# A change to a kernel

A Trainium2 kernel in raw Bass. Each change is traced through the code before it is run; then its result is given, and at the end why.

## The inputs

The reference program's inputs, by name, type and shape:

~~~text
x: float32 [1, 64, 256, 256]
L0_conv_pair: float32 [1, 256, 256, 128]
L0_conv_Wq: float32 [256, 256]
L0_conv_bq: float32 [256]
L0_conv_Wk: float32 [256, 256]
L0_conv_bk: float32 [256]
L0_conv_Wv: float32 [256, 256]
L0_conv_bv: float32 [256]
L0_conv_Wpb: float32 [128, 8]
L0_conv_bpb: float32 [8]
L0_conv_Wo: float32 [256, 256]
L0_conv_bo: float32 [256]
L0_conv_gamma: float32 [256]
L0_conv_beta: float32 [256]
L1_conv_z: float32 [1, 256, 33]
L1_conv_Xw1: float32 [33, 64]
L1_conv_Xb1: float32 [64]
L1_conv_Xw2: float32 [64, 64]
L1_conv_Xb2: float32 [64]
L1_conv_Xw3: float32 [64, 64]
L1_conv_Xb3: float32 [64]
L1_conv_Xwo: float32 [64, 64]
L1_conv_Xfreq: float32 [1, 64]
L1_conv_Yw1: float32 [33, 64]
L1_conv_Yb1: float32 [64]
L1_conv_Yw2: float32 [64, 64]
L1_conv_Yb2: float32 [64]
L1_conv_Yw3: float32 [64, 64]
L1_conv_Yb3: float32 [64]
L1_conv_Ywo: float32 [64, 64]
L1_conv_Yfreq: float32 [1, 64]
L1_conv_bias: float32 [64]
L2_conv_z: float32 [1, 256, 33]
L2_conv_Xw1: float32 [33, 64]
L2_conv_Xb1: float32 [64]
L2_conv_Xw2: float32 [64, 64]
L2_conv_Xb2: float32 [64]
L2_conv_Xw3: float32 [64, 64]
L2_conv_Xb3: float32 [64]
L2_conv_Xwo: float32 [64, 64]
L2_conv_Xfreq: float32 [1, 64]
L2_conv_Yw1: float32 [33, 64]
L2_conv_Yb1: float32 [64]
L2_conv_Yw2: float32 [64, 64]
L2_conv_Yb2: float32 [64]
L2_conv_Yw3: float32 [64, 64]
L2_conv_Yb3: float32 [64]
L2_conv_Ywo: float32 [64, 64]
L2_conv_Yfreq: float32 [1, 64]
L2_conv_bias: float32 [64]
L3_conv_z: float32 [1, 256, 33]
L3_conv_Xw1: float32 [33, 64]
L3_conv_Xb1: float32 [64]
L3_conv_Xw2: float32 [64, 64]
L3_conv_Xb2: float32 [64]
L3_conv_Xw3: float32 [64, 64]
L3_conv_Xb3: float32 [64]
L3_conv_Xwo: float32 [64, 64]
L3_conv_Xfreq: float32 [1, 64]
L3_conv_Yw1: float32 [33, 64]
L3_conv_Yb1: float32 [64]
L3_conv_Yw2: float32 [64, 64]
L3_conv_Yb2: float32 [64]
L3_conv_Yw3: float32 [64, 64]
L3_conv_Yb3: float32 [64]
L3_conv_Ywo: float32 [64, 64]
L3_conv_Yfreq: float32 [1, 64]
L3_conv_bias: float32 [64]
~~~

## The kernel

This version passes the check below.

~~~python
import math
from contextlib import ExitStack
import concourse.bass as bass
from concourse import mybir
import numpy as np
L = 256
D = 256
P = 128
B = L // P
H = 8
HD = D // H
Q = H // 4
C_PAIR = 128
LAYERS = 3
HALF = 64
PAD = L + P
LN_EPS = 1e-5
ROUND = 1.5 * 2.0 ** 23
TWO_PI = (6.28125, 0.0019350051879882812, 3.019916e-07)
PI_BELOW = 3.1415925
CHUNK = 8 * L
CHUNKS = L * L // CHUNK
CHUNK_J = CHUNK // P
BUFFERS = 4
def build(nc, x, xT, pairT, w, wpb, bpb, bcol, brow, zT, w1, w2, fbias, decay, ident, cbias, out):
    fp32 = mybir.dt.float32
    f32r = mybir.dt.float32r
    ALU = mybir.AluOpType
    ACT = mybir.ActivationFunctionType
    N = x.shape[0]
    SCALE = 1.0 / math.sqrt(HD)
    filters_dram = nc.dram_tensor("filters_dram", (LAYERS, P, PAD), fp32, kind="Internal").ap()
    with ExitStack() as ctx:
        def sb(name, shape, dtype=fp32):
            return ctx.enter_context(nc.sbuf_tensor(name, shape, dtype))
        def bank(name):
            return ctx.enter_context(nc.psum_tensor(name, [P, 512], fp32))
        def sem(name):
            return ctx.enter_context(nc.semaphore(name))
        W = sb("W", [P, 4, B, D])
        WS = sb("WS", [P, 4, 2, B, D], f32r)
        wpb_sb = sb("wpb_sb", [P, 32])
        bpb_sb = sb("bpb_sb", [P, 1])
        bcol_sb = sb("bcol_sb", [P, 3, Q])
        bq_scaled = sb("bq_scaled", [P, Q])
        brow_sb = sb("brow_sb", [P, 3, D])
        ident_sb = sb("ident_sb", [P, P])
        cbias_sb = sb("cbias_sb", [P, LAYERS, N])
        minus_half = sb("minus_half", [P, B])
        zT_sb = sb("zT_sb", [P, LAYERS, L])
        w1_sb = sb("w1_sb", [P, LAYERS, HALF])
        w2_sb = sb("w2_sb", [P, 3, LAYERS, HALF])
        fbias_sb = sb("fbias_sb", [P, LAYERS, 4])
        decay_sb = sb("decay_sb", [P, L])
        arg = sb("arg", [P, LAYERS, L])
        turns = sb("turns", [P, LAYERS, L])
        hid = sb("hid", [P, LAYERS, L])
        taps = sb("taps", [P, LAYERS, PAD])
        pair_sb = [sb(f"pair_sb{u}", [P, CHUNK]) for u in range(BUFFERS)]
        pb_stage = sb("pb_stage", [P, 2, 512])
        PB = sb("PB", [P, H, B, L])
        XT = sb("XT", [P, B, L])
        XR = sb("XR", [P, B, D])
        XTS = sb("XTS", [P, 2, B, L], f32r)
        QKS = sb("QKS", [P, 4, Q, L], f32r)
        STACK = sb("STACK", [P, 4, 2, Q, L], f32r)
        V = sb("V", [P, B, D])
        PR = sb("PR", [P, H, B, L])
        PT = sb("PT", [P, H, B, L])
        exp_first = sb("exp_first", [P, 1])
        neg_max = sb("neg_max", [P, H, B])
        row_sum = sb("row_sum", [P, H, B])
        inv_sum = sb("inv_sum", [P, H, B])
        AO = sb("AO", [P, 2, Q, L], f32r)
        Y = sb("Y", [P, B, D])
        stats = sb("stats", [P, B, 6])
        mean_var = sb("mean_var", [P, B, 2])
        var_eps = sb("var_eps", [P, B])
        rstd = sb("rstd", [P, B])
        X1 = sb("X1", [P, B, D])
        X = sb("X", [P, B, D])
        U = sb("U", [P, L])
        US = sb("US", [P, 2, L], f32r)
        OUT = sb("OUT", [P, B, D])
        TP = sb("TP", [P, LAYERS, 2, L])
        TYS = sb("TYS", [P, LAYERS, 2, L], f32r)
        TXS = sb("TXS", [P, LAYERS, 2, L], f32r)
        XS = sb("XS", [P, 2, D], f32r)
        S_bank = [bank("S_bank0"), bank("S_bank1")]
        T_bank = [bank("T_bank0"), bank("T_bank1")]
        A_bank = [bank("A_bank0"), bank("A_bank1")]
        C_bank = [bank("C_bank0"), bank("C_bank1")]
        TURN_BANKS = (A_bank[1], C_bank[1])
        ident_loaded = sem("ident_loaded")
        const_loaded = sem("const_loaded")
        brow_loaded = sem("brow_loaded")
        filt_loaded = sem("filt_loaded")
        wpb_loaded = sem("wpb_loaded")
        const_made = sem("const_made")
        ws_ready = sem("ws_ready")
        bq_ready = sem("bq_ready")
        wq_scaled = sem("wq_scaled")
        filt_mm = sem("filt_mm")
        filt_step = sem("filt_step")
        filt_sin = sem("filt_sin")
        filt_stored = sem("filt_stored")
        pair_loaded = [sem(f"pair_loaded{u}") for u in range(BUFFERS)]
        pb_mm = sem("pb_mm")
        pb_copied = sem("pb_copied")
        pb_turned = sem("pb_turned")
        pb_ready = sem("pb_ready")
        xt_loaded = sem("xt_loaded")
        xr_loaded = sem("xr_loaded")
        toep_loaded = [sem(f"toep_loaded{l}") for l in range(LAYERS)]
        out_stored = sem("out_stored")
        q_done, q_ready = sem("q_done"), sem("q_ready")
        k_done, k_ready = sem("k_done"), sem("k_ready")
        v_done, v_ready = sem("v_done"), sem("v_ready")
        xts_ready = sem("xts_ready")
        qks_step = sem("qks_step")
        stack_loaded = [sem(f"stack_loaded{c}") for c in range(4)]
        s_done = sem("s_done")
        max_done = sem("max_done")
        exp_done = sem("exp_done")
        inv_done = sem("inv_done")
        norm_done = sem("norm_done")
        t_done = sem("t_done")
        pt_even, pt_odd = sem("pt_even"), sem("pt_odd")
        av_done = sem("av_done")
        ao_high, ao_low = sem("ao_high"), sem("ao_low")
        wo_done = sem("wo_done")
        xr_biased = sem("xr_biased")
        res_done = sem("res_done")
        ln_step = sem("ln_step")
        rstd_ready = sem("rstd_ready")
        x1_ready = sem("x1_ready")
        c_done = sem("c_done")
        u_ready, u_low = sem("u_ready"), sem("u_low")
        tys_step = [sem(f"tys_step{l}") for l in range(LAYERS)]
        txs_step = [sem(f"txs_step{l}") for l in range(LAYERS)]
        x_ready = sem("x_ready")
        xs_high, xs_low = sem("xs_high"), sem("xs_low")
        dve_idle, pool_idle = sem("dve_idle"), sem("pool_idle")
        def exists(channel):
            return not isinstance(channel, int) or 0 <= channel < N
        def begins(channel, first):
            return exists(channel) and not (isinstance(channel, int) and channel < first)
        def begins(channel, first):
            return exists(channel) and not (isinstance(channel, int) and channel < first)
        def over_channels(eng, step, ahead, behind):
            for n in range(-ahead, behind + 1):
                step(n)
            with eng.Fori(behind + 1, N - ahead) as n:
                step(n)
            for n in range(N - ahead, N + behind):
                step(n)
        def wait(eng, s, value):
            if not (isinstance(value, int) and value <= 0):
                eng.wait_ge(s, value)
        def wait_apart(eng, s, value, idle):
            if not (isinstance(value, int) and value <= 0):
                eng.wait_ge(s, value)
                eng.sem_inc(idle, 1)
        def split_product(psum, high, low, block1, tiles, tile1, low_sem, low_value, signal):
            def wide(m, lhs, tp, start=False, stop=False):
                return nc.tensor.matmul(psum[:, m * L:(m + 1) * L], lhs[:, m * P:(m + 1) * P],
                                        tiles[:, tp, ::-1], start=start, stop=stop)
            for m in range(B):
                wide(m, high, 0, start=True)
                wide(m, high, 1)
                nc.tensor.matmul(psum[:, m * L + P:(m + 1) * L], block1[:, m * P:(m + 1) * P],
                                 tile1[:, :P - 1:-1], start=False, stop=False)
                if m == 0:
                    nc.tensor.wait_ge(low_sem, low_value)
                last = wide(m, low, 0, stop=True)
            last.then_inc(signal, 1)
        PARTS = ((1, 0), (0, 1), (0, 0))
        def project_T(psum, which, signal):
            for m in range(Q):
                for i, (wp, xp) in enumerate(PARTS):
                    for k in range(B):
                        last = nc.tensor.matmul(psum[:, m * L:(m + 1) * L], WS[:, which, wp, k, m * P:(m + 1) * P],
                                                XTS[:, xp, k, :], start=(i + k == 0),
                                                stop=(i + k == len(PARTS) + B - 2))
            last.then_inc(signal, 1)
        def stack(eng, k, c):
            wait(eng, s_done, 8 * (k - 1) + (2 * c + 2))
            eng.wait_ge(qks_step, 4 * k + 4)
            for g, parts in enumerate((slice(0, 3, 2), slice(1, 3, 1), slice(0, 4, 3), slice(1, 4, 2))):
                eng.dma_start(STACK[32 * g:32 * g + 32, c, :, :, :].bitcast(fp32),
                              QKS[32 * c:32 * c + 32, parts, :, :].bitcast(fp32)).then_inc(stack_loaded[c], 16)
        def load_toeplitz(eng, n, layer):
            src = bass.AP(tensor=filters_dram.tensor, offset=filters_dram.offset + n * PAD + layer * P * PAD,
                          ap=[[1, P], [HALF * PAD, 2], [1, L]])
            eng.dma_start(TP[:, layer, :, :], src).then_inc(toep_loaded[layer], 16)
        block = ctx.enter_context(nc.Block())
        @block.sync
        def _(sp):
            def load_pair(u, chunk):
                sp.dma_start(pair_sb[u][:, :], pairT[:, chunk * CHUNK:(chunk + 1) * CHUNK])\
                    .then_inc(pair_loaded[u], 16)
            def load_xt(n):
                sp.dma_start(XT[:, :, :], xT[bass.ds(n, 1), :, :].rearrange("a (k p) l -> p (a k) l", p=P))\
                    .then_inc(xt_loaded, 16)
            def load_x(n):
                sp.dma_start(XR[:, :, :], x[bass.ds(n, 1), :, :].rearrange("a (b p) d -> p (a b) d", p=P))\
                    .then_inc(xr_loaded, 16)
            for dst, src in ((zT_sb, zT), (w1_sb, w1), (w2_sb, w2), (fbias_sb, fbias), (decay_sb, decay)):
                sp.dma_start(dst[tuple(slice(None) for _ in src.shape)], src).then_inc(filt_loaded, 16)
            for dst, src in ((wpb_sb, wpb), (bpb_sb, bpb)):
                sp.dma_start(dst[:, :], src).then_inc(wpb_loaded, 16)
            sp.dma_start(ident_sb[:, :], ident).then_inc(ident_loaded, 16)
            def next_pair(chunk):
                wait(sp, pb_mm, chunk - BUFFERS + 1)
                load_pair(chunk % BUFFERS, chunk)
            for chunk in range(0, BUFFERS):
                next_pair(chunk)
            for which in range(4):
                sp.dma_start(W[:, which, :, :], w[which].rearrange("(k p) d -> p k d", p=P)).then_inc(const_loaded, 16)
                next_pair(BUFFERS + which)
            for dst, src in ((bcol_sb, bcol), (cbias_sb, cbias)):
                sp.dma_start(dst[tuple(slice(None) for _ in src.shape)], src).then_inc(const_loaded, 16)
            load_xt(0)
            for chunk in range(BUFFERS + 4, CHUNKS):
                next_pair(chunk)
                if chunk == 12:
                    load_x(0)
                    sp.dma_start(brow_sb[:, :, :], bass.AP(tensor=brow.tensor, offset=brow.offset,
                                                           ap=[[0, P], [D, 3], [1, D]])).then_inc(brow_loaded, 16)
                if chunk == 20:
                    sp.wait_ge(xts_ready, 2)
                    load_xt(1)
                if chunk == CHUNKS - 4:
                    stack(sp, 0, 0)
                if chunk == CHUNKS - 2:
                    stack(sp, 0, 1)
            stack(sp, 0, 2)
            stack(sp, 0, 3)
            sp.wait_ge(filt_stored, 16 * LAYERS)
            for layer in range(LAYERS):
                load_toeplitz(sp, 0, layer)
            def next_xt(n):
                sp.wait_ge(xts_ready, 2 * n)
                load_xt(n)
            def next_toeplitz(m, layer):
                sp.wait_ge(c_done, 6 * (m - 1) + (2 * layer + 2))
                load_toeplitz(sp, m, layer)
            def next_x(n):
                sp.wait_ge(res_done, n)
                load_x(n)
            def next_stack(n, c):
                stack(sp, n, c)
            def store(m):
                if not exists(m):
                    return
                sp.wait_ge(x_ready, 3 * m + 3)
                sp.dma_start(out[bass.ds(m, 1), :, :].rearrange("a (b p) d -> p (a b) d", p=P),
                             OUT[:, :, :]).then_inc(out_stored, 16)
            def step(n):
                if begins(n - 4, 1):
                    next_toeplitz(n - 4, 0)
                if begins(n - 1, 2):
                    next_xt(n - 1)
                if begins(n - 2, 1):
                    next_stack(n - 2, 0)
                if begins(n - 2, 1):
                    next_stack(n - 2, 1)
                if begins(n - 2, 1):
                    next_stack(n - 2, 2)
                if begins(n - 4, 1):
                    next_toeplitz(n - 4, 1)
                if begins(n - 2, 1):
                    next_stack(n - 2, 3)
                if begins(n - 3, 1):
                    next_x(n - 3)
                if begins(n - 4, 1):
                    next_toeplitz(n - 4, 2)
                store(n - 5)
            over_channels(sp, step, -1, 5)
            sp.wait_ge(out_stored, 16 * N)
        @block.tensor
        def _(pe):
            def filter_layer(stage):
                if stage:
                    pe.wait_ge(filt_sin, stage)
                for layer in range(LAYERS):
                    dst = S_bank[layer // 2][:, (layer % 2) * L:(layer % 2 + 1) * L]
                    for s in range(2):
                        rows = slice(HALF * s, HALF * (s + 1))
                        lhs = w1_sb[rows, layer, :] if stage == 0 else w2_sb[rows, stage - 1, layer, :]
                        rhs = zT_sb[rows, layer, :] if stage == 0 else hid[rows, layer, :]
                        last = nc.tensor.matmul(dst[rows, :], lhs, rhs, start=True, stop=True)
                last.then_inc(filt_mm, 1)
            def pair_bias(chunk):
                pe.wait_ge(pair_loaded[chunk % BUFFERS], 16 * (chunk // BUFFERS) + 16)
                wait(pe, pb_copied, chunk - 1)
                for c in range(4):
                    last = nc.tensor.matmul(T_bank[chunk % 2][32 * c:32 * c + 32, :], wpb_sb[:, :],
                                            pair_sb[chunk % BUFFERS][:, 512 * c:512 * (c + 1)], start=True, stop=True)
                last.then_inc(pb_mm, 1)
            def turn_bias(chunk):
                if chunk < 0:
                    return
                pe.wait_ge(pb_copied, chunk + 1)
                wait(pe, pb_ready, chunk - 1)
                for t in range(4):
                    last = nc.tensor.transpose(TURN_BANKS[chunk % 2][:, t * P:(t + 1) * P],
                                               pb_stage[:, chunk % 2, t * P:(t + 1) * P], ident_sb[:, :])
                last.then_inc(pb_turned, 1)
            def pair_chunks(first, last):
                for chunk in range(first, last):
                    pair_bias(chunk)
                    turn_bias(chunk - 1)
            pe.wait_ge(filt_loaded, 16 * 5)
            filter_layer(0)
            pe.wait_ge(wpb_loaded, 32)
            pe.wait_ge(ident_loaded, 16)
            pair_chunks(0, 2)
            filter_layer(1)
            pair_chunks(2, 7)
            filter_layer(2)
            pair_chunks(7, 12)
            filter_layer(3)
            pair_chunks(12, 18)
            pe.wait_ge(xts_ready, 2)
            pe.wait_ge(ws_ready, 2)
            project_T(C_bank[0], 0, q_done)
            project_T(A_bank[0], 1, k_done)
            def scores(n, h):
                if not exists(n):
                    return
                if h % 2 == 0:
                    pe.wait_ge(stack_loaded[h // 2], 64 * n + 64)
                if isinstance(n, int) and n == 0 and h == 0:
                    pe.wait_ge(filt_step, 1 + 3 * 9 + LAYERS)
                wait(pe, max_done, 16 * n + (2 * h - 2))
                for b in range(B):
                    last = nc.tensor.matmul(S_bank[h % 2][:, b * L:(b + 1) * L],
                                            STACK[:, h // 2, 0, h % 2, b * P:(b + 1) * P],
                                            STACK[:, h // 2, 1, h % 2, :], start=True, stop=True)
                last.then_inc(s_done, 1)
            def values(n):
                if not exists(n):
                    return
                pe.wait_ge(qks_step, 4 * n + 4)
                for t in range(B):
                    for i, (wp, xp) in enumerate(PARTS):
                        for k in range(B):
                            last = nc.tensor.matmul(A_bank[0][:, t * D:(t + 1) * D],
                                                    XTS[:, xp, k, t * P:(t + 1) * P], WS[:, 2, wp, k, :],
                                                    start=(i + k == 0), stop=(i + k == len(PARTS) + B - 2))
                last.then_inc(v_done, 1)
            def transposes(n, h):
                if not exists(n):
                    return
                pe.wait_ge(norm_done, 16 * n + (2 * h + 2))
                wait(pe, (pt_even, pt_odd)[h % 2], 4 * n + h // 2)
                for b in range(B):
                    for j in range(B):
                        last = nc.tensor.transpose(T_bank[h % 2][:, j * L + b * P:j * L + (b + 1) * P],
                                                   PR[:, h, b, j * P:(j + 1) * P], ident_sb[:, :])
                last.then_inc(t_done, 1)
            def attend(n):
                if not exists(n):
                    return
                pe.wait_ge(pt_even, 4 * n + 4)
                pe.wait_ge(pt_odd, 4 * n + 4)
                pe.wait_ge(v_ready, n + 1)
                wait(pe, res_done, n)
                for q in range(Q):
                    for j in range(B):
                        for c in range(4):
                            h = 4 * q + c
                            last = nc.tensor.matmul(A_bank[1][32 * c:32 * c + 32, q * L:(q + 1) * L],
                                                    V[:, j, HD * h:HD * (h + 1)], PT[:, h, j, :],
                                                    start=(j == 0), stop=(j == B - 1))
                last.then_inc(av_done, 1)
            def project_out(n):
                if not exists(n):
                    return
                pe.wait_ge(ao_low, 2 * n + 2)
                for b in range(B):
                    for i, (wp, ap) in enumerate(PARTS):
                        for k in range(Q):
                            last = nc.tensor.matmul(A_bank[1][:, b * D:(b + 1) * D],
                                                    AO[:, ap, k, b * P:(b + 1) * P], WS[:, 3, wp, k, :],
                                                    start=(i + k == 0), stop=(i + k == len(PARTS) + Q - 2))
                last.then_inc(wo_done, 1)
            def next_q(k):
                if not exists(k):
                    return
                pe.wait_ge(xts_ready, 2 * k + 2)
                wait(pe, u_low, 3 * (k - 3) + 1)
                project_T(C_bank[0], 0, q_done)
            def next_k(k):
                if not exists(k):
                    return
                pe.wait_ge(v_ready, k)
                project_T(A_bank[0], 1, k_done)
            def conv(m, layer, side):
                if not exists(m):
                    return
                if side == 0:
                    pe.wait_ge(toep_loaded[layer], 16 * m + 16)
                    if layer == 0:
                        pe.wait_ge(x1_ready, 2 * m + 2)
                        wait(pe, u_low, 3 * m)
                    else:
                        pe.wait_ge(x_ready, 3 * m + layer)
                    if layer == 1:
                        last_q = 4 * m + 14
                        pe.wait_ge(qks_step, min(last_q, 4 * N) if isinstance(m, int) else last_q)
                    pe.wait_ge(xs_high, 3 * m + (layer + 1))
                    pe.wait_ge(txs_step[layer], 2 * m + 2)
                    split_product(C_bank[0], XS[:, 0, :], XS[:, 1, :], (X if layer else X1)[:, 1, :],
                                  TXS[:, layer, :, :], TP[:, layer, 0, :], xs_low, 3 * m + (layer + 1), c_done)
                else:
                    pe.wait_ge(u_ready, 3 * m + (layer + 1))
                    if layer == 0:
                        wait(pe, x_ready, 3 * m)
                    pe.wait_ge(tys_step[layer], 2 * m + 2)
                    split_product(C_bank[1], US[:, 0, :], US[:, 1, :], U,
                                  TYS[:, layer, :, :], TP[:, layer, 1, :], u_low, 3 * m + (layer + 1), c_done)
            pair_chunks(18, 19)
            values(0)
            pair_chunks(19, 21)
            next_q(1)
            pair_chunks(21, CHUNKS)
            turn_bias(CHUNKS - 1)
            def step(n):
                conv(n - 3, 0, 0)
                scores(n - 1, 2)
                scores(n - 1, 3)
                attend(n - 2)
                scores(n - 1, 4)
                scores(n - 1, 5)
                conv(n - 3, 0, 1)
                if begins(n, 2):
                    next_q(n)
                if begins(n, 1):
                    next_k(n)
                scores(n - 1, 6)
                transposes(n - 1, 0)
                transposes(n - 1, 1)
                scores(n - 1, 7)
                conv(n - 3, 1, 0)
                project_out(n - 2)
                conv(n - 3, 1, 1)
                transposes(n - 1, 2)
                transposes(n - 1, 3)
                if begins(n, 1):
                    values(n)
                transposes(n - 1, 4)
                transposes(n - 1, 5)
                conv(n - 3, 2, 0)
                transposes(n - 1, 6)
                transposes(n - 1, 7)
                scores(n, 0)
                scores(n, 1)
                conv(n - 3, 2, 1)
            over_channels(pe, step, 0, 3)
        @block.scalar
        def _(act):
            def sine(stage):
                act.wait_ge(filt_step, 1 + 9 * (stage + 1))
                nc.scalar.activation(hid[:, :, :], arg[:, :, :], ACT.Sin).then_inc(filt_sin, 1)
            def pair_bias(chunk):
                act.wait_ge(pb_mm, chunk + 1)
                nc.scalar.activation(pb_stage[:, chunk % 2, :], T_bank[chunk % 2][:, :], ACT.Identity,
                                     bias=bpb_sb[:, 0:1]).then_inc(pb_copied, 1)
            def turned(chunk):
                if chunk < 0:
                    return
                act.wait_ge(pb_turned, chunk + 1)
                b, j = divmod(chunk * CHUNK_J, L)
                nc.scalar.copy(PB[:, :, b, j:j + CHUNK_J].rearrange("p h (c t) -> p t c h", c=4),
                               TURN_BANKS[chunk % 2][:, :].rearrange("p (t c e) -> p t c e", t=4, c=4)[:, :, :, 0:H])\
                    .then_inc(pb_ready, 1)
            def pair_chunks(first, last):
                for chunk in range(first, last):
                    pair_bias(chunk)
                    turned(chunk - 1)
            act.wait_ge(wpb_loaded, 32)
            sine(0)
            pair_chunks(0, 5)
            sine(1)
            pair_chunks(5, 10)
            sine(2)
            pair_chunks(10, 14)
            act.wait_ge(filt_step, 1 + 3 * 9 + LAYERS)
            for layer in range(LAYERS):
                act.dma_start(filters_dram[layer], taps[:, layer, :]).then_inc(filt_stored, 16)
            act.wait_ge(const_loaded, 16 * 6)
            nc.scalar.mul(bq_scaled[:, :], bcol_sb[:, 0, :], SCALE).then_inc(bq_ready, 1)
            pair_chunks(14, 18)
            def copy_q(n):
                act.wait_ge(q_done, n + 1)
                for c in range(4):
                    wait(act, stack_loaded[c], 64 * n)
                for q in range(Q):
                    nc.scalar.activation(QKS[:, 0, q, :], C_bank[0][:, q * L:(q + 1) * L], ACT.Identity,
                                         bias=bq_scaled[:, q:q + 1]).then_inc(q_ready, 1)
            def copy_k(n):
                act.wait_ge(k_done, n + 1)
                for q in range(Q):
                    nc.scalar.activation(QKS[:, 2, q, :], A_bank[0][:, q * L:(q + 1) * L], ACT.Identity,
                                         bias=bcol_sb[:, 1, q:q + 1]).then_inc(k_ready, 1)
            act.wait_ge(bq_ready, 1)
            copy_q(0)
            copy_k(0)
            pair_chunks(18, CHUNKS - 4)
            nc.scalar.activation(exp_first[:, :], bpb_sb[:, :], ACT.Exp)
            pair_chunks(CHUNKS - 4, CHUNKS)
            turned(CHUNKS - 1)
            def exps(n, h):
                if not exists(n):
                    return
                for b in range(B):
                    act.wait_ge(max_done, 16 * n + (2 * h + b + 1))
                    nc.scalar.activation(PR[:, h, b, :], PR[:, h, b, :], ACT.Exp, bias=neg_max[:, h, b:b + 1],
                                         scale=-1.0, accum_out=row_sum[:, h, b:b + 1]).then_inc(exp_done, 1)
            def copy_v(n):
                if not exists(n):
                    return
                act.wait_ge(v_done, n + 1)
                wait(act, av_done, n)
                nc.scalar.copy(V[:, :, :], A_bank[0][:, :]).then_inc(v_ready, 1)
            def copy_pt(n, h):
                if not exists(n):
                    return
                act.wait_ge(t_done, 8 * n + (h + 1))
                nc.scalar.copy(PT[:, h, :, :], T_bank[h % 2][:, :]).then_inc((pt_even, pt_odd)[h % 2], 1)
            def copy_ao(n, q):
                if not exists(n):
                    return
                act.wait_ge(av_done, n + 1)
                nc.scalar.activation(AO[:, 0, q, :], A_bank[1][:, q * L:(q + 1) * L], ACT.Identity,
                                     bias=bcol_sb[:, 2, q:q + 1]).then_inc(ao_high, 1)
            def toeplitz_x_high(m, layer):
                if not exists(m):
                    return
                act.wait_ge(toep_loaded[layer], 16 * m + 16)
                nc.scalar.copy(TXS[:, layer, 0, :], TP[:, layer, 0, :]).then_inc(txs_step[layer], 1)
            def x_high(m, layer):
                if not exists(m):
                    return
                if layer == 0:
                    act.wait_ge(x1_ready, 2 * m + 2)
                else:
                    act.wait_ge(x_ready, 3 * m + layer)
                nc.scalar.copy(XS[:, 0, :], (X if layer else X1)[:, 0, :]).then_inc(xs_high, 1)
            def copy_u(m, layer):
                if not exists(m):
                    return
                act.wait_ge(c_done, 6 * m + (2 * layer + 1))
                nc.scalar.copy(US[:, 0, :], C_bank[0][:, 0:L])
                nc.scalar.copy(U[:, :], C_bank[0][:, L:2 * L]).then_inc(u_ready, 1)
            def step(n):
                x_high(n - 3, 0)
                toeplitz_x_high(n - 3, 0)
                copy_pt(n - 2, 6)
                exps(n - 1, 0)
                exps(n - 1, 1)
                copy_u(n - 3, 0)
                exps(n - 1, 2)
                exps(n - 1, 3)
                copy_v(n - 1)
                copy_ao(n - 2, 0)
                copy_ao(n - 2, 1)
                toeplitz_x_high(n - 3, 1)
                x_high(n - 3, 1)
                if begins(n, 1):
                    copy_q(n)
                toeplitz_x_high(n - 3, 2)
                if begins(n, 1):
                    copy_k(n)
                copy_pt(n - 1, 0)
                exps(n - 1, 4)
                copy_u(n - 3, 1)
                exps(n - 1, 5)
                exps(n - 1, 6)
                copy_pt(n - 1, 2)
                copy_pt(n - 1, 3)
                x_high(n - 3, 2)
                exps(n - 1, 7)
                copy_pt(n - 1, 4)
                copy_pt(n - 1, 5)
                copy_u(n - 3, 2)
            over_channels(act, step, 0, 3)
        @block.vector
        def _(dve):
            steps = [0]
            def chained(ins):
                steps[0] += 1
                ins.then_inc(filt_step, 1)
                dve.wait_ge(filt_step, steps[0])
            chained(nc.vector.memset(taps[:, :, :], 0.0))
            dve.wait_ge(filt_loaded, 16 * 5)
            for stage in range(3):
                dve.wait_ge(filt_mm, stage + 1)
                for layer in range(LAYERS):
                    chained(nc.vector.tensor_scalar(arg[:, layer, :],
                                                    S_bank[layer // 2][:, (layer % 2) * L:(layer % 2 + 1) * L],
                                                    fbias_sb[:, layer, stage:stage + 1], fbias_sb[:, layer, 3:4],
                                                    ALU.add, ALU.mult))
                chained(nc.vector.tensor_scalar(turns[:, :, :], arg[:, :, :], 1.0 / (2.0 * math.pi), ROUND,
                                                ALU.mult, ALU.add))
                chained(nc.vector.tensor_scalar_sub(turns[:, :, :], turns[:, :, :], ROUND))
                for part in TWO_PI:
                    chained(nc.vector.scalar_tensor_tensor(arg[:, :, :], turns[:, :, :], -part, arg[:, :, :],
                                                           ALU.mult, ALU.add))
                chained(nc.vector.tensor_scalar(arg[:, :, :], arg[:, :, :], PI_BELOW, -PI_BELOW, ALU.min, ALU.max))
            dve.wait_ge(filt_mm, 4)
            for layer in range(LAYERS):
                chained(nc.vector.tensor_tensor(taps[:, layer, 0:L],
                                                S_bank[layer // 2][:, (layer % 2) * L:(layer % 2 + 1) * L],
                                                decay_sb[:, :], ALU.mult))
            dve.wait_ge(const_loaded, 16 * 6)
            nc.vector.tensor_scalar_mul(W[:, 0, :, :].rearrange("p k d -> p (k d)"),
                                        W[:, 0, :, :].rearrange("p k d -> p (k d)"), SCALE).then_inc(wq_scaled, 1)
            dve.wait_ge(wq_scaled, 1)
            flat = "p w k d -> p w (k d)"
            nc.vector.tensor_copy(WS[:, :, 0, :, :].rearrange(flat), W[:, :, :, :].rearrange(flat)).then_inc(ws_ready, 1)
            dve.wait_ge(ws_ready, 1)
            nc.vector.tensor_tensor(WS[:, :, 1, :, :].rearrange(flat), W[:, :, :, :].rearrange(flat),
                                    WS[:, :, 0, :, :].bitcast(fp32).rearrange(flat), ALU.subtract).then_inc(ws_ready, 1)
            def split_low(n, which):
                if not exists(n):
                    return
                ready, psum = ((q_ready, C_bank[0]), (k_ready, A_bank[0]))[which]
                dve.wait_ge(ready, 2 * n + 2)
                for q in range(Q):
                    bias = bcol_sb[:, 1, q:q + 1] if which else bq_scaled[:, q:q + 1]
                    nc.vector.scalar_tensor_tensor(QKS[:, 2 * which + 1, q, :], psum[:, q * L:(q + 1) * L], bias,
                                                   QKS[:, 2 * which, q, :].bitcast(fp32), ALU.add, ALU.subtract)\
                        .then_inc(qks_step, 1)
            dve.wait_ge(bq_ready, 1)
            split_low(0, 0)
            split_low(0, 1)
            def next_image(m, layer):
                dve.wait_ge(c_done, 6 * m + (2 * layer + 2))
                if layer == LAYERS - 1:
                    wait(dve, out_stored, 16 * m)
                dst = OUT if layer == LAYERS - 1 else X
                nc.vector.scalar_tensor_tensor(dst[:, :, :].rearrange("p b d -> p (b d)"),
                                               (X if layer else X1)[:, :, :].rearrange("p b d -> p (b d)"),
                                               cbias_sb[:, layer, bass.ds(m, 1)], C_bank[1][:, :],
                                               ALU.mult, ALU.add).then_inc(x_ready, 1)
            def image(m, layer):
                if exists(m):
                    next_image(m, layer)
            def x_low(m, layer):
                if not exists(m):
                    return
                dve.wait_ge(xs_high, 3 * m + (layer + 1))
                nc.vector.tensor_tensor(XS[:, 1, :], (X if layer else X1)[:, 0, :], XS[:, 0, :].bitcast(fp32),
                                        ALU.subtract).then_inc(xs_low, 1)
            def image_low(m, layer):
                if not exists(m):
                    return
                dve.wait_ge(u_ready, 3 * m + (layer + 1))
                nc.vector.tensor_tensor(US[:, 1, :], C_bank[0][:, 0:L], US[:, 0, :].bitcast(fp32), ALU.subtract)\
                    .then_inc(u_low, 1)
            def maxima(n, h):
                if not exists(n):
                    return
                wait_apart(dve, s_done, 8 * n + (h + 1), dve_idle)
                for b in range(B):
                    if isinstance(n, int) and n == 0 and h == 0:
                        dve.wait_ge(pb_ready, (b + 1) * (CHUNKS // B))
                    nc.vector.tensor_tensor_reduce(out=PR[:, h, b, :], in0=S_bank[h % 2][:, b * L:(b + 1) * L],
                                                   in1=PB[:, h, b, :], scale=-1.0, scalar=3.0e38, op0=ALU.add,
                                                   op1=ALU.min, accum_out=neg_max[:, h, b:b + 1])\
                        .then_inc(max_done, 1)
            def inverse(n, h):
                if not exists(n):
                    return
                dve.wait_ge(exp_done, 16 * n + (2 * h + 2))
                nc.vector.reciprocal(inv_sum[:, h, :], row_sum[:, h, :]).then_inc(inv_done, 1)
            def copy_pt(n, h):
                if not exists(n):
                    return
                dve.wait_ge(t_done, 8 * n + (h + 1))
                nc.vector.tensor_copy(PT[:, h, :, :].rearrange("p j i -> p (j i)"), T_bank[1][:, :])\
                    .then_inc(pt_odd, 1)
            def attention_low(n, q):
                if not exists(n):
                    return
                dve.wait_ge(ao_high, 2 * n + 2)
                nc.vector.scalar_tensor_tensor(AO[:, 1, q, :], A_bank[1][:, q * L:(q + 1) * L],
                                               bcol_sb[:, 2, q:q + 1], AO[:, 0, q, :].bitcast(fp32),
                                               ALU.add, ALU.subtract).then_inc(ao_low, 1)
            def residual(n):
                if not exists(n):
                    return
                dve.wait_ge(wo_done, n + 1)
                dve.wait_ge(xr_biased, n + 1)
                wait(dve, x1_ready, 2 * n)
                nc.vector.tensor_tensor(Y[:, :, :].rearrange("p b d -> p (b d)"), A_bank[1][:, :],
                                        XR[:, :, :].rearrange("p b d -> p (b d)"), ALU.add).then_inc(res_done, 1)
            def statistics(n):
                if not exists(n):
                    return
                dve.wait_ge(res_done, n + 1)
                for b in range(B):
                    nc.vector.bn_stats(stats[:, b, :], Y[:, b, :]).then_inc(ln_step, 1)
            def centre(n):
                if not exists(n):
                    return
                wait_apart(dve, ln_step, 7 * n + 2, dve_idle)
                for b in range(B):
                    nc.vector.bn_aggr(mean_var[:, b, :], stats[:, b, :]).then_inc(ln_step, 1)
                dve.wait_ge(ln_step, 7 * n + 4)
                nc.vector.tensor_scalar_add(var_eps[:, :], mean_var[:, :, 1], LN_EPS).then_inc(ln_step, 1)
                for b in range(B):
                    nc.vector.scalar_tensor_tensor(Y[:, b, :], Y[:, b, :], mean_var[:, b, 0:1], brow_sb[:, 1, :],
                                                   ALU.subtract, ALU.mult).then_inc(ln_step, 1)
            def normalised(n):
                if not exists(n):
                    return
                dve.wait_ge(ln_step, 7 * n + 7)
                dve.wait_ge(rstd_ready, n + 1)
                wait(dve, x_ready, 3 * n - 2)
                for b in range(B):
                    nc.vector.scalar_tensor_tensor(X1[:, b, :], Y[:, b, :], rstd[:, b:b + 1], brow_sb[:, 2, :],
                                                   ALU.mult, ALU.add).then_inc(x1_ready, 1)
            def step(n):
                maxima(n - 1, 5)
                image(n - 3, 0)
                attention_low(n - 2, 0)
                inverse(n - 1, 3)
                x_low(n - 3, 1)
                attention_low(n - 2, 1)
                if begins(n, 1):
                    split_low(n, 0)
                maxima(n - 1, 6)
                if begins(n, 1):
                    split_low(n, 1)
                copy_pt(n - 1, 1)
                maxima(n - 1, 7)
                image_low(n - 3, 1)
                inverse(n - 1, 4)
                residual(n - 2)
                inverse(n - 1, 5)
                statistics(n - 2)
                inverse(n - 1, 6)
                image(n - 3, 1)
                centre(n - 2)
                x_low(n - 3, 2)
                inverse(n - 1, 7)
                normalised(n - 2)
                image_low(n - 3, 2)
                x_low(n - 2, 0)
                maxima(n, 0)
                maxima(n, 1)
                copy_pt(n - 1, 7)
                image(n - 3, 2)
                maxima(n, 2)
                maxima(n, 3)
                image_low(n - 2, 0)
                inverse(n, 0)
                inverse(n, 1)
                inverse(n, 2)
                maxima(n, 4)
            over_channels(dve, step, 0, 3)
        @block.gpsimd
        def _(pool):
            nc.gpsimd.memset(minus_half[:, :], -0.5).then_inc(const_made, 1)
            pool.wait_ge(const_made, 1)
            pool.wait_ge(const_loaded, 16 * 6)
            def split_xt_high(n):
                wait_apart(pool, xt_loaded, 16 * n + 16, pool_idle)
                wait_apart(pool, v_done, n, pool_idle)
                nc.gpsimd.tensor_scalar(XTS[:, 0, :, :], XT[:, :, :], 1.0, 1.0, ALU.mult, ALU.mult)\
                    .then_inc(xts_ready, 1)
            def split_xt_low(n):
                pool.wait_ge(xts_ready, 2 * n + 1)
                nc.gpsimd.tensor_tensor(XTS[:, 1, :, :], XT[:, :, :], XTS[:, 0, :, :].bitcast(fp32), ALU.subtract)\
                    .then_inc(xts_ready, 1)
            def toeplitz_high(m, layer):
                if not exists(m):
                    return
                wait_apart(pool, toep_loaded[layer], 16 * m + 16, pool_idle)
                wait_apart(pool, c_done, 6 * (m - 1) + (2 * layer + 2), pool_idle)
                nc.gpsimd.tensor_scalar(TYS[:, layer, 0, :], TP[:, layer, 1, :], 1.0, 1.0, ALU.mult, ALU.mult)\
                    .then_inc(tys_step[layer], 1)
            def toeplitz_x_low(m, layer):
                if not exists(m):
                    return
                pool.wait_ge(txs_step[layer], 2 * m + 1)
                nc.gpsimd.tensor_tensor(TXS[:, layer, 1, :], TP[:, layer, 0, :],
                                        TXS[:, layer, 0, :].bitcast(fp32), ALU.subtract).then_inc(txs_step[layer], 1)
            def toeplitz_low(m, layer):
                if not exists(m):
                    return
                pool.wait_ge(tys_step[layer], 2 * m + 1)
                nc.gpsimd.tensor_tensor(TYS[:, layer, 1, :], TP[:, layer, 1, :],
                                        TYS[:, layer, 0, :].bitcast(fp32), ALU.subtract).then_inc(tys_step[layer], 1)
            split_xt_high(0)
            split_xt_low(0)
            pool.wait_ge(brow_loaded, 16)
            def normalise(n, h):
                if not exists(n):
                    return
                wait_apart(pool, inv_done, 8 * n + (h + 1), pool_idle)
                for b in range(B):
                    nc.gpsimd.tensor_scalar(PR[:, h, b, :], PR[:, h, b, :], inv_sum[:, h, b:b + 1], 1.0,
                                            ALU.mult, ALU.mult).then_inc(norm_done, 1)
            def bias_x(n):
                if not exists(n):
                    return
                pool.wait_ge(xr_loaded, 16 * n + 16)
                for b in range(B):
                    last = nc.gpsimd.tensor_tensor(XR[:, b, :], XR[:, b, :], brow_sb[:, 0, :], ALU.add)
                last.then_inc(xr_biased, 1)
            def deviation(n):
                if not exists(n):
                    return
                pool.wait_ge(ln_step, 7 * n + 5)
                nc.gpsimd.tensor_tensor(rstd[:, :], var_eps[:, :], minus_half[:, :], ALU.pow).then_inc(rstd_ready, 1)
            def step(n):
                if begins(n - 3, 1):
                    split_xt_high(n - 3)
                if begins(n - 3, 1):
                    split_xt_low(n - 3)
                toeplitz_low(n - 6, 0)
                toeplitz_high(n - 6, 1)
                toeplitz_low(n - 6, 1)
                normalise(n - 4, 0)
                normalise(n - 4, 1)
                normalise(n - 4, 2)
                toeplitz_x_low(n - 6, 1)
                bias_x(n - 5)
                toeplitz_x_low(n - 6, 2)
                normalise(n - 4, 3)
                normalise(n - 4, 4)
                normalise(n - 4, 5)
                toeplitz_high(n - 6, 2)
                normalise(n - 4, 6)
                deviation(n - 5)
                normalise(n - 4, 7)
                toeplitz_low(n - 6, 2)
                toeplitz_high(n - 5, 0)
                toeplitz_x_low(n - 5, 0)
            over_channels(pool, step, -3, 6)
def kernel(**inputs):
    import concourse.bacc as bacc
    from concourse.bass_utils import run_bass_kernel_spmd as run
    a = {k: np.asarray(v) for k, v in inputs.items()}
    f32 = np.float32
    x = a["x"][0]
    n = x.shape[0]
    def on_partitions(blocks, width):
        t = np.zeros((P,) + width, f32)
        for s, per_layer in enumerate(blocks):
            for layer, arr in enumerate(per_layer):
                t[HALF * s:HALF * s + arr.shape[0], layer, :arr.shape[1]] = arr
        return t
    def filt(name):
        return [[a[f"L{layer}_conv_{s}{name}"] for layer in range(1, 4)] for s in "XY"]
    zT = on_partitions([[a[f"L{layer}_conv_z"][0, ::-1].T for layer in range(1, 4)]] * 2, (LAYERS, L))
    w1 = on_partitions(filt("w1"), (LAYERS, HALF))
    w2 = np.stack([on_partitions(filt(k), (LAYERS, HALF)) for k in ("w2", "w3", "wo")], 1)
    fbias = np.zeros((P, LAYERS, 4), f32)
    for k, name in enumerate(("b1", "b2", "b3", "freq")):
        for s, arrs in enumerate(filt(name)):
            for layer, arr in enumerate(arrs):
                fbias[HALF * s:HALF * (s + 1), layer, k] = arr.reshape(-1)
    t = np.linspace(0.0, 1.0, L).astype(f32)
    deltas = np.linspace(math.log(0.01) / 1.5, math.log(0.01) / 0.3, n).astype(f32)
    window = np.exp(-np.abs(deltas)[:, None].astype(np.float64) * t[None, ::-1]).astype(f32)
    decay = np.zeros((P, L), f32)
    decay[0:n] = window / (2 * L)
    decay[HALF:HALF + n] = window
    by_pair = np.arange(D).reshape(4, 2, HD).transpose(1, 0, 2).reshape(D)
    wpb = np.zeros((C_PAIR, 32), f32)
    wpb[:, :H] = a["L0_conv_Wpb"]
    bpb = np.zeros((4, 32), f32)
    bpb[:, :H] = a["L0_conv_bpb"]
    arrays = {
        "x": x,
        "xT": x.transpose(0, 2, 1),
        "pairT": a["L0_conv_pair"][0].reshape(B, P, L, C_PAIR).transpose(3, 0, 2, 1).reshape(C_PAIR, L * L),
        "w": np.stack([a["L0_conv_Wq"][:, by_pair], a["L0_conv_Wk"][:, by_pair], a["L0_conv_Wv"], a["L0_conv_Wo"]]),
        "wpb": wpb,
        "bpb": bpb.reshape(P, 1),
        "bcol": np.stack([b.reshape(Q, P).T for b in
                          (a["L0_conv_bq"][by_pair], a["L0_conv_bk"][by_pair], a["L0_conv_bv"])], 1),
        "brow": np.stack([a[f"L0_conv_{k}"] for k in ("bo", "gamma", "beta")]),
        "zT": zT, "w1": w1, "w2": w2, "fbias": fbias, "decay": decay,
        "ident": np.eye(P, dtype=f32),
        "cbias": np.broadcast_to(np.stack([a[f"L{layer}_conv_bias"] for layer in range(1, 4)]), (P, LAYERS, n)),
    }
    arrays = {f"in_{k}": np.ascontiguousarray(v) for k, v in arrays.items()}
    nc = bacc.Bacc("TRN2", target_bir_lowering=False, num_devices=1)
    args = [nc.dram_tensor(k, v.shape, mybir.dt.from_np(v.dtype), kind="ExternalInput").ap() for k, v in arrays.items()]
    args.append(nc.dram_tensor("out", (n, L, D), mybir.dt.float32, kind="ExternalOutput").ap())
    build(nc, *args)
    got = run(nc, [arrays], core_ids=[0])
    return got.results[0]["out"].reshape(1, n, L, D)
~~~

## The check

Each version is built for the chip and then run in the instruction-level simulator with its race detector on. The run must end, and the outputs must be finite and agree with the reference within bounds. A version can fail by a data race, a semaphore race, a deadlock, NaN or inf, wrong values, a read of memory that it has not written, or a refusal by the build. The simulator fills memory that was never written with NaN and refuses most reads of bytes that still belong to an earlier tile.

## Change 1, to the kernel above

~~~diff
--- before.py
+++ after.py
@@ -80,6 +80,7 @@
         X1 = sb("X1", [P, B, D])
         X = sb("X", [P, B, D])
         U = sb("U", [P, L])
+        U_last = sb("U_last", [P, B, L])
         US = sb("US", [P, 2, L], f32r)
         OUT = sb("OUT", [P, B, D])
         TP = sb("TP", [P, LAYERS, 2, L])
@@ -143,8 +144,8 @@
         dve_idle, pool_idle = sem("dve_idle"), sem("pool_idle")
         def exists(channel):
             return not isinstance(channel, int) or 0 <= channel < N
-        def begins(channel, first):
-            return exists(channel) and not (isinstance(channel, int) and channel < first)
+        def is_last(channel):
+            return isinstance(channel, int) and channel == N - 1
         def begins(channel, first):
             return exists(channel) and not (isinstance(channel, int) and channel < first)
         def over_channels(eng, step, ahead, behind):
@@ -161,6 +162,13 @@
             if not (isinstance(value, int) and value <= 0):
                 eng.wait_ge(s, value)
                 eng.sem_inc(idle, 1)
+        def plain_product(psum, block0, block1, tile, signal):
+            for m in range(B):
+                nc.tensor.matmul(psum[:, m * L:(m + 1) * L], block0[:, m * P:(m + 1) * P], tile[:, ::-1],
+                                 start=True, stop=False)
+                last = nc.tensor.matmul(psum[:, m * L + P:(m + 1) * L], block1[:, m * P:(m + 1) * P],
+                                        tile[:, :P - 1:-1], start=False, stop=True)
+            last.then_inc(signal, 1)
         def split_product(psum, high, low, block1, tiles, tile1, low_sem, low_value, signal):
             def wide(m, lhs, tp, start=False, stop=False):
                 return nc.tensor.matmul(psum[:, m * L:(m + 1) * L], lhs[:, m * P:(m + 1) * P],
@@ -410,6 +418,10 @@
                     if layer == 1:
                         last_q = 4 * m + 14
                         pe.wait_ge(qks_step, min(last_q, 4 * N) if isinstance(m, int) else last_q)
+                    if is_last(m):
+                        src = X if layer else X1
+                        plain_product(C_bank[0], src[:, 0, :], src[:, 1, :], TP[:, layer, 0, :], c_done)
+                        return
                     pe.wait_ge(xs_high, 3 * m + (layer + 1))
                     pe.wait_ge(txs_step[layer], 2 * m + 2)
                     split_product(C_bank[0], XS[:, 0, :], XS[:, 1, :], (X if layer else X1)[:, 1, :],
@@ -418,6 +430,9 @@
                     pe.wait_ge(u_ready, 3 * m + (layer + 1))
                     if layer == 0:
                         wait(pe, x_ready, 3 * m)
+                    if is_last(m):
+                        plain_product(C_bank[1], U_last[:, 0, :], U_last[:, 1, :], TP[:, layer, 1, :], c_done)
+                        return
                     pe.wait_ge(tys_step[layer], 2 * m + 2)
                     split_product(C_bank[1], US[:, 0, :], US[:, 1, :], U,
                                   TYS[:, layer, :, :], TP[:, layer, 1, :], u_low, 3 * m + (layer + 1), c_done)
@@ -537,12 +552,12 @@
                 nc.scalar.activation(AO[:, 0, q, :], A_bank[1][:, q * L:(q + 1) * L], ACT.Identity,
                                      bias=bcol_sb[:, 2, q:q + 1]).then_inc(ao_high, 1)
             def toeplitz_x_high(m, layer):
-                if not exists(m):
+                if not exists(m) or is_last(m):
                     return
                 act.wait_ge(toep_loaded[layer], 16 * m + 16)
                 nc.scalar.copy(TXS[:, layer, 0, :], TP[:, layer, 0, :]).then_inc(txs_step[layer], 1)
             def x_high(m, layer):
-                if not exists(m):
+                if not exists(m) or is_last(m):
                     return
                 if layer == 0:
                     act.wait_ge(x1_ready, 2 * m + 2)
@@ -553,6 +568,9 @@
                 if not exists(m):
                     return
                 act.wait_ge(c_done, 6 * m + (2 * layer + 1))
+                if is_last(m):
+                    nc.scalar.copy(U_last[:, :, :].rearrange("p k l -> p (k l)"), C_bank[0][:, :]).then_inc(u_ready, 1)
+                    return
                 nc.scalar.copy(US[:, 0, :], C_bank[0][:, 0:L])
                 nc.scalar.copy(U[:, :], C_bank[0][:, L:2 * L]).then_inc(u_ready, 1)
             def step(n):
@@ -650,13 +668,13 @@
                 if exists(m):
                     next_image(m, layer)
             def x_low(m, layer):
-                if not exists(m):
+                if not exists(m) or is_last(m):
                     return
                 dve.wait_ge(xs_high, 3 * m + (layer + 1))
                 nc.vector.tensor_tensor(XS[:, 1, :], (X if layer else X1)[:, 0, :], XS[:, 0, :].bitcast(fp32),
                                         ALU.subtract).then_inc(xs_low, 1)
             def image_low(m, layer):
-                if not exists(m):
+                if not exists(m) or is_last(m):
                     return
                 dve.wait_ge(u_ready, 3 * m + (layer + 1))
                 nc.vector.tensor_tensor(US[:, 1, :], C_bank[0][:, 0:L], US[:, 0, :].bitcast(fp32), ALU.subtract)\
@@ -778,20 +796,20 @@
                 nc.gpsimd.tensor_tensor(XTS[:, 1, :, :], XT[:, :, :], XTS[:, 0, :, :].bitcast(fp32), ALU.subtract)\
                     .then_inc(xts_ready, 1)
             def toeplitz_high(m, layer):
-                if not exists(m):
+                if not exists(m) or is_last(m):
                     return
                 wait_apart(pool, toep_loaded[layer], 16 * m + 16, pool_idle)
                 wait_apart(pool, c_done, 6 * (m - 1) + (2 * layer + 2), pool_idle)
                 nc.gpsimd.tensor_scalar(TYS[:, layer, 0, :], TP[:, layer, 1, :], 1.0, 1.0, ALU.mult, ALU.mult)\
                     .then_inc(tys_step[layer], 1)
             def toeplitz_x_low(m, layer):
-                if not exists(m):
+                if not exists(m) or is_last(m):
                     return
                 pool.wait_ge(txs_step[layer], 2 * m + 1)
                 nc.gpsimd.tensor_tensor(TXS[:, layer, 1, :], TP[:, layer, 0, :],
                                         TXS[:, layer, 0, :].bitcast(fp32), ALU.subtract).then_inc(txs_step[layer], 1)
             def toeplitz_low(m, layer):
-                if not exists(m):
+                if not exists(m) or is_last(m):
                     return
                 pool.wait_ge(tys_step[layer], 2 * m + 1)
                 nc.gpsimd.tensor_tensor(TYS[:, layer, 1, :], TP[:, layer, 1, :],
~~~

### Trace

1. Hunks in order.
 - New SBUF tensor `U_last` [P, B, L], fp32.
 - The first of two identical `begins` definitions becomes `is_last`.
 - New `plain_product`: four fp32 matmuls into one PSUM bank, one increment of `signal`.
 - `conv` side 0: for the last channel, `plain_product` into `C_bank[0]` from X or X1 and `TP[:, layer, 0, :]`, skipping waits on `xs_high`, `txs_step` and `xs_low`.
 - `conv` side 1: for the last channel, into `C_bank[1]` from `U_last` and `TP[:, layer, 1, :]`, skipping `tys_step` and `u_low`.
 - ScalarE: `toeplitz_x_high` and `x_high` return early for the last channel; `copy_u` copies the whole of `C_bank[0]` to `U_last`.
 - VectorE: `x_low` and `image_low` return early.
 - GpSimd: `toeplitz_high`, `toeplitz_x_low` and `toeplitz_low` return early.

2. Names and space. The second `def begins` remains, so every caller still finds it. `decay[HALF:HALF + n]` bounds N by 64. Bytes per partition before the change: W+WS 24576; wpb, bpb, bcol, bq 164; brow, ident, cbias, minus_half 4360; zT, w1, w2, fbias, decay 7216; arg, turns, hid, taps 13824; pair buffers 32768; pb_stage and PB 20480; XT, XR, XTS 8192; QKS and STACK 24576; V, PR, PT 34816; softmax scalars 196; AO and Y 6144; norm scalars 80; X1, X, U, US, OUT 9216; TP, TYS, TXS, XS 20480. The total is 207088. Adding 2048 gives 209136. The Trainium skill's SBUF page puts usable space at about 208 KiB, so about 3,700 bytes remain. Some twenty small tensors, each rounded up by under 32 bytes, cost less than 640. It fits.

3. Does `is_last` see a Python integer on every engine when the last channel comes?
 - PE, ScalarE and VectorE use `over_channels(..., 0, 3)`: integers 0..3, a register loop 4..N-1, integers N..N+2. `n - 3` reaches N-4 in the register loop and N-1 at n=N+2. `n - 2`, in `x_low(n - 2, 0)` and `image_low(n - 2, 0)`, reaches N-3 in the loop and N-1 at n=N+1.
 - GpSimd uses (-3, 6): integers 3..6, loop 7..N+2, integers N+3..N+5. `n - 6` is N-1 at N+5 and `n - 5` is N-1 at N+4; in the loop they reach N-4 and N-3.
 All engines therefore switch for exactly the same channel, and no earlier integer trip has m=N-1 for a stack of channels large enough for these loops.

4. Do the remaining counts still reach their waits? With N=64 and m=63:
 - `wait(pe, u_low, 3 * m)` asks 189; channels 0..62 give 63*3 = 189. It is met.
 - `wait(pe, u_low, 3 * (k - 3) + 1)` has k at most 63, so 181. It is met.
 - `xs_high`, `xs_low`, `txs_step[layer]` and `tys_step[layer]` are awaited only with the user's own m; every m=63 waiter is skipped with its producer: `split_product` by the return, `x_low`, `toeplitz_x_low` and `toeplitz_low` by their own tests.
 - `u_ready` still rises once per layer through the `U_last` copy, reaching 192. Side 1 asks 190, 191, 192.
 - `c_done` rises once per `plain_product`, six per channel, so `image` asking 380, 382, 384 and `copy_u` asking 379, 381, 383 are met.
 - `qks_step` at layer 1 is clamped to 4*64 = 256, the number produced.
 No wait is orphaned. Each of these semaphores keeps a single incrementing engine, so no second source can meet a wait.

5. Is the arithmetic the same? `split_product` forms high*tile_high + high*tile_low + low*tile_high for block 0 over L columns, and block1 times `tile1[:, :P - 1:-1]` in the upper P columns. `plain_product` uses block0 times `tile[:, ::-1]` and the same block1 term. For m=0 it writes columns 0..255, adds on 128..255; for m=1 it writes 256..511, adds on 384..511. Operands are `src[:, 0, :]`, [P, 256], sliced into 128-column pieces. This is the unsplit fp32 product.

6. Does `start=True` for m=1 damage m=0? By the skill's PSUM page, first_mm clears bits over the whole bank, not data. Group m=0 has already issued both matmuls and receives no further accumulation. Columns 0..127 of each group never see a matmul with stop=True. The page says last_mm has no observable effect on hardware; whether the simulator inspects such columns is not printed. The upper columns get start, then accumulate with the bits set. The numeric result closes.

7. Are the operands legal? Both inputs are fp32 in SBUF on partitions 0..127, the output fits a bank, and a reversed fp32 moving operand of step -1 already occurs in `tile1[:, :P - 1:-1]`; the new one is 256 long, inside 512. ScalarE reads PSUM and writes SBUF fp32 [P, 512], both flat; legal.

8. Who writes the operands first? X1 is covered by `x1_ready` 2m+2, both halves; X by `x_ready` 3m+layer, both halves in one instruction. TP[:, layer] is covered by `toep_loaded[layer]` 16m+16 on side 0, ahead of the return; side 1 follows on the same PE stream. `U_last` is written whole by `copy_u` before `u_ready`, which side 1 awaits. No unwritten byte is read.

9. Did a skipped wait order a later overwrite?
 - `C_bank[0]`, layer 0 of m=63: reads by `image_low(62, 2)` are behind `u_low` 189, and that op itself waited on `u_ready`, hence on ScalarE's copy.
 - `C_bank[0]`, layer 1: the ScalarE read of layer 0 is behind the chain `u_ready` 190 → side 1 → `c_done` 380 → `image` → `x_ready` 190, awaited by side 0 of layer 1. `image_low` no longer reads the bank. Layer 2 repeats this.
 - `C_bank[1]`, layer 0: `x_ready` 189 covers `image(62, 2)`; later layers pass through the next side 0's `x_ready` wait.
 - `U_last`, layer 1 write: `copy_u` waits for `c_done` 381; that product waited on `x_ready` 190, which follows `c_done` 380, the completion of the earlier `U_last` reads.
 - X: `image(63, 1)` overwrites X in place after `c_done` 382, so PE's new block-0 read of X is complete.
 - X at `image(63, 0)`: `x_low(62, 2)` waited for the ScalarE read, and `c_done` 380 follows channel 62's matmuls. The same-engine read in `x_low` is covered too: `conv(62, 2, 0)` awaited `xs_low`.
 Every pair is ordered.

10. Did removing instructions take protection from neighbours? `load_toeplitz` for m=63 awaits `c_done` of channel 62, which still uses split products and thus awaited `txs_step` and `tys_step`. `image(63, 1)` reads X written on the same VectorE, but its `c_done` wait follows `x_ready`. On GpSimd, the N+4 and N+5 trips lose only last-channel work; `normalise`, `bias_x` and `deviation` carry their own waits. ScalarE's N+2 trip is left with `copy_u` and its own waits. `store(63)` still awaits `x_ready` 192.

11. Weighing. No fault was found. The riskiest new access is PE reading `U_last` directly while ScalarE reuses it per layer; `act.wait_ge(c_done, 6 * m + (2 * layer + 1))` together with the side-0 `x_ready` wait closes it. The residue is the partial stop coverage and the modest SBUF margin. The forecast is that the check passes.

Verdict before the run: it passes the check (chance of passing: 91 in 100).

### Result

The version passed the check. It also gave the right result on a Trainium2 chip.

## Why change 1 passed

A near version failed with a data race:

~~~text
PsumBankConflict: PSUM bank conflict (core 0): Activation READ(C_bank0) and the earlier DVE READ(C_bank0) both use PSUM bank 6, partitions 0-31, and nothing orders them: the earlier instruction is DVE instruction #4314 and engine Activation is only synchronized with DVE instructions through #4312.
Prior Instruction I-3274 : DVE TensorCopy wait:S[c_done]>=379 out=[dt.float32@U_set:[[256, 128], [1, 256]]] in=[dt.float32@C_bank0_set+256:[[512, 128], [1, 256]]]  update:S[u_low]++1
Current Instruction I-2598 : ACT TensorCopy wait:S[c_done]>=379 out=[dt.float32@U0_set:[[256, 128], [1, 256]]] in=[dt.float32@C_bank0_set:[[512, 128], [1, 256]]]  update:S[u_ready]++1
~~~

From that version to this one:

~~~diff
--- before.py
+++ after.py
@@ -81,5 +81,5 @@
         X = sb("X", [P, B, D])
         U = sb("U", [P, L])
-        U0 = sb("U0", [P, L])
+        U_last = sb("U_last", [P, B, L])
         US = sb("US", [P, 2, L], f32r)
         OUT = sb("OUT", [P, B, D])
@@ -432,6 +432,5 @@
                         wait(pe, x_ready, 3 * m)
                     if is_last(m):
-                        pe.wait_ge(u_low, 3 * m + (layer + 1))
-                        plain_product(C_bank[1], U0[:, :], U, TP[:, layer, 1, :], c_done)
+                        plain_product(C_bank[1], U_last[:, 0, :], U_last[:, 1, :], TP[:, layer, 1, :], c_done)
                         return
                     pe.wait_ge(tys_step[layer], 2 * m + 2)
@@ -571,5 +570,5 @@
                 act.wait_ge(c_done, 6 * m + (2 * layer + 1))
                 if is_last(m):
-                    nc.scalar.copy(U0[:, :], C_bank[0][:, 0:L]).then_inc(u_ready, 1)
+                    nc.scalar.copy(U_last[:, :, :].rearrange("p k l -> p (k l)"), C_bank[0][:, :]).then_inc(u_ready, 1)
                     return
                 nc.scalar.copy(US[:, 0, :], C_bank[0][:, 0:L])
@@ -676,9 +675,5 @@
                                         ALU.subtract).then_inc(xs_low, 1)
             def image_low(m, layer):
-                if not exists(m):
-                    return
-                if is_last(m):
-                    dve.wait_ge(c_done, 6 * m + (2 * layer + 1))
-                    nc.vector.tensor_copy(U[:, :], C_bank[0][:, L:2 * L]).then_inc(u_low, 1)
+                if not exists(m) or is_last(m):
                     return
                 dve.wait_ge(u_ready, 3 * m + (layer + 1))
~~~

The riskiest place is the hand-over of `C_bank[0]` for channel 63. The near version let two engines evacuate it together. ScalarE copied `C_bank[0][:, 0:L]` into `U0` and VectorE copied `C_bank[0][:, L:2 * L]` into `U`, both on `S[c_done]>=379` (6*63+1) and nothing else. The message names that pair, I-3274 and I-2598: bank 6, disjoint columns, nothing ordering them.

The deciding rule is in both the message and the Trainium skill's PSUM page. Two engines may not be in one bank and quadrant at once, reads against reads and disjoint columns included.

The passing version removes the second reader. `image_low` returns on `is_last(m)`, and one ScalarE instruction copies all of `C_bank[0][:, :]` into `U_last`, then raises `u_ready`. The PE waits for that before side 1. Its next write to the bank waits for `x_ready`, which follows the `c_done` of that side 1.

For ordinary channels, `dve.wait_ge(u_ready, 3 * m + (layer + 1))` puts VectorE's read after ScalarE's two.

The trace in hindsight. The forecast was right, and step 9 decided it: "`image_low` no longer reads the bank" is exactly what separates this version from the near one. It did not spell out that two reads alone would conflict.

Step 4 is false in "Each of these semaphores keeps a single incrementing engine". `txs_step[layer]` is raised by ScalarE in `toeplitz_x_high` and by GpSimd in `toeplitz_x_low`. They stay ordered, since the second waits for 2m+1, and both are skipped for the last channel.

The other sums hold: 209136 bytes, 189, 190 and 380 to 382. The message's 379 agrees with the assumed N=64. The pass settles the doubts on SBUF space and on columns without `stop`.

To carry over. When a change lets two of ScalarE, VectorE and TensorE work on halves of one PSUM result, check that a wait orders them on the bank and quadrant, even if both only read disjoint columns.
